# A change to a kernel

A Trainium2 kernel in raw Bass. Each change is traced through the code before it is run; then its result is given, and at the end why.

## The inputs

From the reference program:

~~~python
kernel_name = 'mk_xattn_ffn_d2_seqx_r8_3f48c3'
~~~

The reference program's inputs, by name, type and shape:

~~~text
x: float32 [16, 64, 512]
ctx_4096: float32 [16, 64, 512]
L0_ffn_U1: float32 [512, 128]
L0_ffn_V1: float32 [128, 2752]
L0_ffn_U2: float32 [1376, 128]
L0_ffn_V2: float32 [128, 512]
L0_ffn_b1: float32 [2752]
L0_ffn_b2: float32 [512]
L1_xattn_Wq: float32 [1536, 512]
L1_xattn_Wk: float32 [384, 512]
L1_xattn_Wv: float32 [384, 512]
L1_xattn_Wo: float32 [512, 1536]
L1_ffn_gate_w: float32 [16, 512]
L1_ffn_bias: float32 [16]
L1_ffn_Wg: float32 [16, 256, 512]
L1_ffn_Wu: float32 [16, 256, 512]
L1_ffn_Wd: float32 [16, 512, 256]
L1_ffn_Sg: float32 [256, 512]
L1_ffn_Su: float32 [256, 512]
L1_ffn_Sd: float32 [512, 256]
~~~

## The kernel

This version passes the check below. Parts that the changes do not touch are left out, as marked.

~~~python
from contextlib import ExitStack
import concourse.bass as bass
from concourse import mybir
F32 = mybir.dt.float32
BF16 = mybir.dt.bfloat16
I32 = mybir.dt.int32
U32 = mybir.dt.uint32
ALU = mybir.AluOpType
ACT = mybir.ActivationFunctionType
AX_X = mybir.AxisListType.X
P = 128
QD = 32
B, S, D = 16, 64, 512
T = B * S
J = T // P
KC = D // P
DH = 8
RANK, INTER = 128, 1376
NF = -(-INTER // P)
LASTF = INTER - (NF - 1) * P
G, HG, HD = 4, 4, 96
NQT = G * 3
E, I, TOPK = 16, 256, 4
EW = (KC + I // P) * D
ENTRIES = 48
TILES = T * TOPK // P + E - 1
RING = 4
PIECES = EW // D
EARLY = 4
TURNED = 5
WARM = 8
EPS = 1e-5
SCALE = float(HD) ** -0.5
def build(nc, x_d, ctx_d, ctxT_d, cst_d, u1_d, v1_d, u2_d, v2_d, b1_d, b2_d,
          wq_d, wk_d, wv_d, wo_d, gw_d, gb_d, we_d, ws_d, free_d, out_d):
    slot_d = nc.dram_tensor("slot_rows", ((P + 1) * P, D), F32, kind="Internal").ap()
    quads_d = slot_d.rearrange("(c a j) (b e) -> c b j a e", a=4, j=QD, b=4)
    zrow_d = nc.dram_tensor("second_norm_rows", (2, P, D), F32, kind="Internal").ap()
    zquad_d = zrow_d.rearrange("n (a j) (b e) -> n b j a e", a=4, b=4)
    prob_d = nc.dram_tensor("probabilities", (2, P, D), F32, kind="Internal").ap()
    pquad_d = prob_d.rearrange("n (a j) (b e) -> n b j a e", a=4, b=4)
    id_d = nc.dram_tensor("slots", (P, 2 * P), F32, kind="Internal").ap()
    with ExitStack() as stack:
        def sb(name, shape, dt=F32):
            return stack.enter_context(nc.sbuf_tensor(name, shape, dt))
        def sem(name):
            return stack.enter_context(nc.semaphore(name))
# ... lines 48 to 53 left out
        rq = sb("rq", [P, 8192])
        kv = sb("kv", [P, 14336])
        zrow = sb("zrow", [P, 2, D])
        ident, blk8 = (cst[:, i * P:(i + 1) * P] for i in range(2))
# ... lines 58 to 63 left out
        tokid = cst[:, c0 + 144:c0 + 153]
        part = cst[:, c0 + 144:c0 + 145]
        landed = cst[:, c0 + 153:c0 + 154]
        part4 = cst[:, c0 + 154:c0 + 155]
# ... lines 68 to 95 left out
        wv = rq[:, 5632:5632 + KC * G * HD].rearrange("p (k m) -> p k m", k=KC)
        kT = kv[:, 0:8192].rearrange("p (g b s) -> p g b s", g=G, b=B)
        v = kv[:, 8192:14336].rearrange("p (b c) -> p b c", b=B)
        ering = kv[:, 0:RING * EW]
        wsh = r1[:, 0:EW]
        zs = r1[:, 3072:3072 + J * I].rearrange("p (a n) -> p a n", a=J // 2)
        shg = [rq[:, 2048:2560], rq[:, 3072:3584]]
        graw = kv[:, 8192:8192 + EARLY * D].rearrange("p (j d) -> p j d", j=EARLY)
        xrow = rq[:, 0:1024].rearrange("p (n d) -> p n d", n=2)
        xT = rq[:, 1024:2048].rearrange("p (n c) -> p n c", n=2)
# ... lines 106 to 112 left out
        nmz = sb("nmz", [P, J])
        zquad = sb("zquad", [P, D])
        gw = sb("gw", [P, KC, E])
        gb = sb("gb", [P, E])
# ... lines 117 to 157 left out
        ringi = sb("ringi", [P, E], I32)
        late = sb("late", [P, D])
        idrow = late[:, 0:2 * P].rearrange("p (a c) -> p a c", c=2)
        ids = sb("ids", [P, P + 1], I32)
        wts = sb("wts", [P, P + 1])
        sidx = sb("sidx", [P, 4], I32)
        blank = rq[:, 7168:8192]
        ps = stack.enter_context(nc.psum_tensor("ps", [P, 8, 512], F32))
        nE = tb[:, 0, :]
        s_cst = sem("identity_and_blocks_loaded")
        s_tables = sem("count_constants_loaded")
        s_c = [sem(f"context_rows_loaded{j}") for j in range(J)]
        s_x = [sem(f"x_rows_loaded{j}") for j in range(J)]
        s_wk = sem("wk_loaded")
        s_wv = [sem(f"wv_loaded{i}") for i in range(2)]
        s_ct0 = [sem(f"first_ctxT_loaded{i}") for i in range(2)]
        s_ct = [sem(f"ctxT_loaded{h}") for h in range(J // 2)]
        s_ffw = sem("ffn_weights_loaded")
        s_small = sem("gate_weights_loaded")
        s_wq = sem("wq_loaded")
        s_wo = [sem(f"wo_loaded{i}") for i in range(2)]
        s_wkv2 = sem("wk_wv_loaded_again")
        s_ws = sem("shared_weights_loaded")
        s_ms = sem("memsets_done")
        s_idz = sem("slots_freed")
        s_pad = sem("free_rows_zeroed")
        chain_v = sem("vector_chain")
        chain_p = sem("pool_chain")
        s_stat = sem("stats_done")
        s_rstd = sem("rstd_done")
        s_ncm = sem("ctx_negmax_done")
        s_nmr = sem("x_shift_done")
        s_ek = sem("exp_k_done")
        s_eq = sem("exp_q_done")
        s_tr = sem("transposes_done")
        s_trc = sem("transposes_copied")
        s_kvs = sem("kvs_done")
        s_kvm = sem("kvs_masked")
        s_a = sem("first_attention_done")
        s_qt = sem("exp_q_turned")
        s_rec = sem("q_sums_inverted")
# ... lines 199 to 209 left out
        s_prc = sem("kv_projection_copied")
        s_pt = sem("rank_in_done")
        s_ptc = sem("rank_in_copied")
        s_gu = sem("ffn_gate_up_done")
        s_sil = sem("ffn_silu_done")
        s_act = sem("ffn_act_done")
        s_oz = sem("rank_out_done")
        s_ozc = sem("rank_out_copied")
        s_fo = sem("ffn_rows_done")
        s_x2 = sem("x2_done")
        s_q = sem("q_done")
        s_qca = sem("q_copied_act")
        s_qcv = sem("q_copied_dve")
        s_s = sem("scores_done")
        s_snm = sem("score_negmax_done")
        s_p = sem("exp_done")
        s_pn = sem("probs_done")
        s_pst = [sem(f"probs_stored{i}") for i in range(2)]
        s_pld = sem("probs_loaded")
        s_ptt = sem("probs_turned")
        s_o = sem("pv_done")
        s_oc = sem("pv_copied")
        s_op = sem("o_projection_done")
        s_x3 = sem("x3_done")
        s_fill = sem("slot_rows_zeroed")
        s_zs = [sem(f"rows_placed{k}") for k in range(TOPK)]
        s_cb = sem("counters_ready")
        s_mk = sem("expert_mask_done")
        s_top = sem("first_token_sorted")
        s_front = sem("front_experts_ready")
        s_free = sem("free_column_done")
        s_sl = sem("slots_done")
        s_sc = [sem(f"ids_scattered{k}") for k in range(TOPK)]
        s_tabl = sem("load_table_done")
        s_tabc = sem("table_columns_done")
        s_tabt = sem("table_columns_transposed")
        s_tab = sem("tables_done")
# ... lines 247 to 280 left out
        def unit():
            return ("kv", fill.pop(0))
        prog += [("a_stat", 0), ("a_prep", 0), ("a_stat", 1), ("kv_half",), ("a_t", 0), unit(), ("a_prep", 1), unit(),
                 ("a_q", 0), ("a_stat", 2), ("a_kvs", 0), ("a_t", 1), ("a_prep", 2), unit(), ("a_q", 1), ("a_stat", 3)]
# ... lines 285 to 307 left out
        for h in range(2):
            beside = {0: [(1, 6), (1, 7)], 1: [(2, j) for j in range(4)]}[h]
            for c in range(NF):
# ... lines 311 to 325 left out
                if h == 1 and c in (6, 8, 10):
                    prog.append(("ln_t", 2, c // 2 - 3))
            prog.append(unit() if h == 0 else ("kv", lat_units[0][0]))
            prog += [("f_z", h, NF - 1), ("f_oz", h)]
            if h == 1:
                prog.append(("kv", lat_units[0][1]))
            if h == 0:
                prog.append(("f_in", 1))
# ... lines 334 to 336 left out
        for i, u in enumerate(lat_units[0][2:]):
            if i < 4:
                prog.append(("ln_stat", 2, 4 + i))
            prog.append(("kv", u))
            if i < 4:
                prog.append(("ln_z", 2, 4 + i))
# ... lines 343 to 347 left out
        NU = 2 * B
        turned_of = ((10, 1, "ln_z"), (11, 0, "ln_t"), (11, 2, "ln_m0"), (11, 1, "ln_m1"), (12, 2, "ln_m2"), (12, 1, "ln_m3"),
                     (13, 1, "gate"), (14, 1, "place"))
        WAY = [((7, 0, "op0"), (9, 0, "op1"), (9, 1, "ln_stat")) + turned_of,
               ((7, 0, "op0"), (8, 0, "op1"), (9, 1, "ln_stat")) + turned_of,
               ((6, 0, "op0"), (7, 0, "opm"), (8, 0, "op1"), (8, 1, "ln_stat"), (9, 1, "ln_z"), (10, 2, "ln_t"),
                (10, 1, "gate"), (11, 1, "place")),
               ((6, 0, "op0"), (7, 0, "op1"), (7, 1, "ln_stat"), (8, 1, "ln_z"), (9, 2, "ln_t"), (9, 1, "gate"),
                (10, 1, "place"))]
        def way(n, place):
            here = [("ln_m", 3, j, int(what[4])) if what[:4] == "ln_m" else (what, 3, j) if what[:3] == "ln_" else (what, j)
                    for j in range(J) for off, at, what in WAY[(j >= 4) + (j >= 5) + (j >= 6)]
                    if at == place and n == 4 * j + off + ((j, what) == (0, "place"))]
            prog.extend(sorted(here, key=lambda step: ("ln_z", "ln_stat").index(step[0]) if step[0] in ("ln_z", "ln_stat") else 2))
        BESIDE = {25: (0,), 29: (1,), 32: (2,)}
        since = len(prog)
        for n in range(NU + 1):
            if n < NU:
                prog.append(("s", n))
            prog += [("gate_v", step[1]) for step in prog[since:] if step[0] == "gate"]
            since = len(prog)
            if 2 <= n <= NU:
# ... lines 370 to 372 left out
            if n < len(lat_units[1]):
                prog.append(("kv", lat_units[1][n]))
            for j in BESIDE.get(n, ()):
                prog.append(("sh_gu", j))
# ... lines 377 to 388 left out
            if n == 14:
                prog.append(("front",))
        prog += [("sh_gu", 3), ("pv", NU - 1), ("ln_t", 3, J - 2), ("op0", J - 1), ("gate", J - 2), ("gate_v", J - 2)]
        prog += [("sh_silu", a) for a in range(EARLY // 2)]
        prog += [("op1", J - 1), ("ln_stat", 3, J - 1), ("place", J - 2), ("sh_gu", 4), ("ln_z", 3, J - 1), ("sh_d", 0),
                 ("ln_t", 3, J - 1), ("sh_d", 1), ("gate", J - 1), ("gate_v", J - 1), ("sh_gu", 5), ("place", J - 1),
                 ("count",), ("route", 0), ("sh_gu", 6), ("route", 1), ("sh_d", 2), ("sh_d", 3), ("sh_gu", 7), ("tables",),
                 ("sh_d", 4), ("sh_d", 5), ("sh_d", 6), ("sh_d", 7)]
        def off_pe(layer, j):
            return layer == 2 or layer == 3 and j < TURNED
        def order(kinds):
            return {step: i for i, step in enumerate(p for p in prog if p[0] in kinds and not (p[0] == "ln_t" and off_pe(*p[1:3])))}
        TRN = {step: i for i, step in enumerate(p for p in prog if p in order(("a_t", "ln_t", "gate", "front", "place", "count"))
                                                or p == ("t", NU - 1))}
        KVN = order(("kv",))
        LNN = order(("ln_z",))
        STN = order(("a_stat", "ln_stat"))
        block = stack.enter_context(nc.Block())
        def halves(unit):
            return slice(S * unit[-1], S * unit[-1] + S)
        def load_expert(sp, expert, at, landed):
            for c in range(PIECES):
                sp.dma_start(ering[:, bass.ds(at + c * D, D)],
                             we_d[bass.ds(expert, 1), :, c * D:(c + 1) * D].rearrange("a p n -> (a p) n")).then_inc(landed, 16)
        def load_block(eng, block_of, par, landed, parts=range(4)):
            for b in parts:
                eng.dma_start(xrow[b * QD:(b + 1) * QD, par, :].rearrange("p (a e) -> p a e", a=4),
                              quads_d[bass.ds(block_of, 1), b, :, :, :].rearrange("x j a e -> (x j) a e")).then_inc(landed, 16)
        def load_first_block(eng):
            for b in range(4):
                eng.dma_start(xrow[b * QD:(b + 1) * QD, 0, :].rearrange("p (a e) -> p a e", a=4),
                              quads_d[0, b, :, :, :]).then_inc(s_gx[0], 16)
        RANK_IN = (6, 2)
        EARLY_KV = len(ctx_units) + len(lat_units[0])
        def kv_bank(n):
            return ps[:, {12: 7, 13: 7, 14: 7, 15: 2}.get(n, 6 + n % 2 if n < EARLY_KV else 7), :]
        def shared_bank(i):
            return ps[:, (4 if i < J - 2 else 2) + i % 2, :]
        def shared_down(j):
            return ps[:, (6 if j < J - 2 else 0) + j % 2, :]
        @block.sync
        def _(sp):
            def load_wo(i):
                sp.dma_start(wo[:, 6 * i:6 * i + 6, :], wo_d.rearrange("p (m d) -> p m d", m=NQT)[:, 6 * i:6 * i + 6, :])\
                    .then_inc(s_wo[i], 16)
# ... lines 434 to 450 left out
            sp.dma_start(gb[:, :], gb_d.to_broadcast((P, E))).then_inc(s_small, 16)
            sp.dma_start(late[:, 0:2 * P], cst_d[:, 2 * P:4 * P]).then_inc(s_tables, 16)
            sp.dma_start(cst[:, 2 * P:], cst_d[:, 4 * P:]).then_inc(s_tables, 16)
            sp.wait_ge(s_ms, 2)
# ... lines 455 to 468 left out
            def turn_rows(j):
                sp.wait_ge(s_z, LNN[("ln_z", 2, j)] + 1)
                sp.dma_start(zrow_d[j % 2], zrow[:, LNN[("ln_z", 2, j)] % 2, :]).then_inc(s_zst[j % 2], 16)
                if j:
                    sp.wait_ge(s_zt2, j)
                sp.wait_ge(s_zst[j % 2], 16 * (j // 2 + 1))
                for b in range(4):
                    sp.dma_start(zquad[b * QD:(b + 1) * QD, :].rearrange("p (a e) -> p a e", a=4),
                                 zquad_d[j % 2, b, :, :, :]).then_inc(s_zld, 16)
            for j in range(4):
                turn_rows(j)
            sp.wait_ge(s_fo, J)
            sp.wait_ge(s_xb, J)
            sp.wait_ge(s_act, 2 * NF)
            sp.dma_start(wk2, wk_d.rearrange("p (k m) -> p k m", k=KC)).then_inc(s_wkv2, 16)
            sp.dma_start(wv2, wv_d.rearrange("p (k m) -> p k m", k=KC)).then_inc(s_wkv2, 16)
            for j in range(4, J):
                turn_rows(j)
            load_wo(0)
            sp.wait_ge(s_cb, 1)
            for n in range(NU - 1):
                if n == len(lat_units[1]):
                    sp.wait_ge(s_pr, len(KVN))
                    load_wo(1)
                sp.wait_ge(s_pn, n + 1)
                sp.dma_start(prob_d[n % 2], prob[:, n % 2].rearrange("p b u i -> p (b u i)")).then_inc(s_pst[n % 2], 16)
                if n:
                    sp.wait_ge(s_ptt, n)
                sp.wait_ge(s_pst[n % 2], 16 * (n // 2 + 1))
                for b in range(4):
                    sp.dma_start(late[b * QD:(b + 1) * QD, :].rearrange("p (a e) -> p a e", a=4),
                                 pquad_d[n % 2, b, :, :, :]).then_inc(s_pld, 16)
            sp.wait_ge(s_front, 1)
            front_of = [sp.value_load(fronti[0:1, i:i + 1], min_val=0, max_val=E - 1) for i in range(2)]
            sp.wait_ge(s_s, NU)
            for i in range(2):
                load_expert(sp, front_of[i], i * EW, s_wdma[i])
            for k in range(TOPK):
                sp.wait_ge(s_zs[k], 16 * J)
            load_first_block(sp)
            for i in range(2):
                sp.wait_ge(s_wdma[i], 16 * PIECES)
                sp.sem_inc(s_w, 1)
            sp.wait_ge(s_tab, 1)
            load_block(sp, sp.value_load(tab[0:1, 1:2], min_val=0, max_val=P), 1, s_gx[1], range(2))
            for j in range(J):
                sp.wait_ge(s_x4, j + 1)
                sp.dma_start(out_d[j * P:(j + 1) * P, :], xr[:, j, :]).then_inc(s_out, 16)
            sp.wait_ge(s_tabl, 1)
            loads = sp.value_load(head[0:1, 2:3], min_val=TOPK, max_val=E)
# ... lines 519 to 527 left out
        def _(pool):
            def link(ins, n=[0]):
                n[0] += 1
                ins.then_inc(chain_p, 1)
                pool.wait_ge(chain_p, n[0])
# ... lines 533 to 538 left out
            def root(col):
                stats[0] += 1
                pool.wait_ge(s_stat, stats[0])
                link(pool.tensor_scalar(ve[:, col:col + 1], mv[:, col, 1:2], EPS, None, ALU.add))
                pool.tensor_tensor(rstd[:, col:col + 1], ve[:, col:col + 1], half[:, :], ALU.pow).then_inc(s_rstd, 1)
            def place_ids(j):
                for k in range(TOPK):
                    if j:
                        pool.wait_ge(s_sc[k], 16 * j)
                    pool.indirect_dma_start(
                        out=id_d.rearrange("a (b c) -> (a b) c", c=2),
                        out_offset=bass.IndirectOffsetOnAxis(ap=sloti[:, j, k:k + 1], axis=0),
                        in_=tokw[:, j, k, :], in_offset=None).then_inc(s_sc[k], 16)
            for step in prog:
                if step[0] == "a_stat":
                    root(step[1])
                elif step == ("f_in", 0):
                    pool.wait_ge(s_tables, 32)
                    pool.tensor_copy(counters[:, :], late[:, 0:2 * P]).then_inc(s_cb, 1)
                elif step[0] == "x1":
                    j = step[1]
# ... lines 560 to 613 left out
            def rows_before(i):
                return pool.value_load(tab[3:4, bass.ds(i, 1)], min_val=16, max_val=8 * TILES + 16)
            tail = pool.value_load(head[0:1, 4:5], min_val=28, max_val=TILES - 3)
            for i in range(4):
                add_rows(i, i % 2, (None, 16, 16, 32)[i])
            for first, end in ((4, 12), (12, 24), (24, tail)):
                with pool.Fori(first, end, 2) as n:
                    for i, par in ((n, 0), (n + 1, 1)):
                        add_rows(i, par, rows_before(i))
                if first < 24:
                    pool.drain()
            for i in range(4):
                add_rows(tail + i, i % 2, rows_before(tail + i), i >= 2)
            pool.wait_ge(s_ys[0], 8 * tail + 32)
            pool.wait_ge(s_ys[1], 8 * tail + 32)
        @block.scalar
        def _(act):
            act.dma_start(ctxT[:, 0:2, 0:256], ctxT_d[:, 0:2, 0:256]).then_inc(s_ct0[0], 16)
            act.dma_start(ctxT[:, 2:4, 0:256], ctxT_d[:, 2:4, 0:256]).then_inc(s_ct0[1], 16)
            act.dma_start(wv[:, 2:4, :], wv_d.rearrange("p (k m) -> p k m", k=KC)[:, 2:4, :]).then_inc(s_wv[1], 16)
            act.dma_start(ctxT[:, :, 256:512], ctxT_d[:, :, 256:512]).then_inc(s_ct[1], 16)
            act.dma_start(wk, wk_d.rearrange("p (k m) -> p k m", k=KC)).then_inc(s_wk, 16)
            act.wait_ge(s_ms, 2)
            act.activation(ssum[:, 0, :], zero[:, 0:4], ACT.Exp)
            def copied(step, dst):
                n = TRN[step]
                act.wait_ge(s_tr, n + 1)
                act.copy(dst, ps[:, n % 2, :] if len(dst.shape) == 2 else
                         ps[:, n % 2, :].rearrange("p (k t) -> p k t", k=KC)).then_inc(s_trc, 1)
            for step in prog:
                kind = step[0]
                if kind == "a_prep":
                    j = step[1]
                    act.wait_ge(s_c[j], 16)
                    act.wait_ge(s_ncm, j + 1)
                    if j >= 2:
                        act.wait_ge(s_tr, TRN[("a_t", j - 2)] + 1)
                    act.activation(ek[:, j % 2, :].rearrange("p (c b i) -> p b c i", c=KC, b=4),
                                   crow[:, j, :].rearrange("p (b c i) -> p b c i", b=4, c=KC), ACT.Exp, bias=ncm[:, j:j + 1],
                                   accum_out=ksum[:, j:j + 1]).then_inc(s_ek, 1)
                elif kind == "a_q":
                    j = step[1]
                    act.wait_ge(s_x[j], 16)
# ... lines 657 to 675 left out
                elif kind == "ln_m":
# ... lines 677 to 681 left out
                    for q in range(4):
                        ins = act.copy(zT[q * QD:(q + 1) * QD, :, j * P + a * QD:j * P + (a + 1) * QD],
                                       zquad[a * QD:(a + 1) * QD, :].rearrange("p (k f) -> p k f", k=KC)
                                       [:, :, q * QD:(q + 1) * QD])
                    ins.then_inc(s_zm, 1)
                elif kind == "ln_t" and not off_pe(*step[1:]):
                    copied(step, zT[:, :, step[2] * P:(step[2] + 1) * P])
                elif kind == "kv":
                    unit = step[1]
                    n = KVN[step]
                    bank = kv_bank(n)
                    act.wait_ge(s_pr, n + 1)
                    if unit[0] == "k":
                        _, t, h, _ = unit
                        bs = slice(8 * h, 8 * h + 8)
                        act.copy(kT[0:HD, t, bs, halves(unit)],
                                 bank[0:HD, :].rearrange("p (b s) -> p b s", b=8))
# ... lines 699 to 713 left out
                        act.wait_ge(s_ffw, 6 * 16)
                    if n >= 2:
                        act.wait_ge(s_act, n - 1)
                    act.wait_ge(s_gu, n + 1)
                    act.activation(hs[0:m, n % 2, :], ps[0:m, 2 + n % 2, :], ACT.Silu,
                                   bias=b1[0:m, c:c + 1]).then_inc(s_sil, 1)
                elif kind == "f_oz":
                    act.wait_ge(s_oz, step[1] + 1)
                    act.copy(oz, ps[:, 6, :]).then_inc(s_ozc, 1)
                elif kind == "q":
                    _, q, g = step
                    if q == 1 and g == 0:
                        act.wait_ge(s_fill, 5 * 16)
                    act.wait_ge(s_q, 4 * q + g + 1)
                    act.copy(qT[0:HD, q % 2, :, 4 * g:4 * g + 3, :].rearrange("p b h s -> p h b s"),
                             ps[0:HD, 4:6, :].rearrange("p a b -> p (a b)")[:, 0:768]
                             .rearrange("p (h b s) -> p h b s", h=3, b=4)).then_inc(s_qca, 1)
                    if (q, g) == (3, G - 1):
                        act.dma_start(wsh, ws_d).then_inc(s_ws, 16)
                elif step == ("t", NU - 1):
                    act.wait_ge(s_o, NU - 2)
                    copied(step, probT[:, (NU - 1) % 2, :])
                elif kind == "s":
                    n = step[1]
                    act.wait_ge(s_snm, n + 1)
                    if n >= 2:
                        act.wait_ge(s_pst[n % 2], 16 * (n // 2))
                    for u in range(4):
                        e = act.activation(prob[:, n % 2, :, u, :] if n < NU - 1 else
                                           prob_last[:, u, :].rearrange("p (b i) -> p b i", b=4),
                                           ps[:, 2 + n % 2, u * P:(u + 1) * P].rearrange("p (b i) -> p b i", b=4), ACT.Exp,
                                           bias=snm[:, n % 4, u:u + 1], scale=SCALE,
                                           accum_out=ssum[:, n % 4, u:u + 1])
                    e.then_inc(s_p, 1)
                elif kind == "pv":
                    n = step[1]
                    b, hf = divmod(n, 2)
                    j = b // 2
                    side = slice(S * (b % 2), S * (b % 2) + S)
                    act.wait_ge(s_o, n + 1)
                    if j >= 2 and b % 2 == 0 and hf == 0:
                        act.wait_ge(s_op, j - 1)
                    src = ps[:, 6, :].rearrange("p (g h q) -> p g h q", g=2, h=HG)
                    dst = oT[:, j % 2, 6 * hf:6 * hf + 6, side].rearrange("p (g t) q -> p g t q", g=2)
                    for g in range(2):
                        act.copy(dst[0:HD, g, :, :], src[0:HD, g, 0:3, :])
                    for t in range(3):
                        c = act.copy(dst[HD:P, :, t, :], src[32 * t:32 * t + 32, :, 3, :])
                    c.then_inc(s_oc, 1)
                elif kind == "gate":
                    j = step[1]
                    n = TRN[step]
                    act.wait_ge(s_tr, n + 1)
# ... lines 767 to 798 left out
            def z_copy(i, par):
                act.wait_ge(s_tz, i + 1)
                act.copy(zgT[:, par, :], ps[:, 2 + par, 0:I]).then_inc(s_tzc, 1)
            def silu(i, par):
                act.wait_ge(s_eg, i + 1)
                act.activation(sg[:, par, :], ps[:, 4 + par, 0:I], ACT.Silu).then_inc(s_esil, 1)
            def x_load(i, par):
                block_of = act.value_load(tab[0:1, bass.ds(i, 1)], min_val=0, max_val=P)
                act.wait_ge(s_txc, i - 1)
                load_block(act, block_of, par, s_gx[par])
# ... lines 809 to 814 left out
            def act_step(i, par, more=True):
                z_copy(i - 1, 1 - par)
                if more:
                    x_load(i + 3, 1 - par)
                silu(i, par)
# ... lines 820 to 842 left out
        def _(dve):
            count = [0]
            def link(ins):
                count[0] += 1
                ins.then_inc(chain_v, 1)
                dve.wait_ge(chain_v, count[0])
            def probs(n):
                dve.wait_ge(s_p, n + 1)
                link(dve.reciprocal(srs[:, n % 4, :], ssum[:, n % 4, :]))
                if n == NU - 1:
                    dve.tensor_tensor(prob_last, prob_last,
                                      srs[:, n % 4, :].rearrange("p (u a) -> p u a", a=1).to_broadcast((P, 4, P)),
                                      ALU.mult).then_inc(s_pn, 1)
                    return
                dve.tensor_tensor(prob[:, n % 2], prob[:, n % 2],
                                  srs[:, n % 4, :].rearrange("p (b u i) -> p b u i", b=1, i=1).to_broadcast((P, 4, 4, QD)),
                                  ALU.mult).then_inc(s_pn, 1)
            def pick(row, j, to):
                link(dve.tensor_tensor(ohs[:, :, :], onehot[:, j, :, :],
                                       row.rearrange("p (a e) -> p a e", a=1).to_broadcast((P, TOPK, E)), ALU.mult))
                link(dve.tensor_reduce(to, ohs[:, :, :], AX_X, ALU.add))
# ... lines 864 to 867 left out
            def chosen(to, row, op, key, values):
                link(dve.scalar_tensor_tensor(hit, row, key, values, op, ALU.mult))
                return dve.tensor_reduce(to, hit, AX_X, ALU.add)
            def route_loads():
                dve.wait_ge(s_trc, TRN[("count",)] + 1)
# ... lines 873 to 888 left out
            def route_columns():
# ... lines 890 to 893 left out
                link(dve.tensor_tensor(eu, endT, used, ALU.mult))
                link(dve.tensor_scalar(behind, part, endT[:, E - 1:E], None, ALU.is_ge))
                link(chosen(cols[:, 0:1], startT, ALU.is_le, part, skip))
                link(dve.tensor_scalar(cols[:, 0:1], cols[:, 0:1], part, float(P), ALU.add, ALU.min))
                link(dve.scalar_tensor_tensor(cols[:, 0:1], behind, float(P), cols[:, 0:1], ALU.mult, ALU.max))
                link(chosen(cols[:, 1:2], startT, ALU.is_le, part, used))
                link(dve.tensor_scalar(order, cols[:, 1:2], -1.0, None, ALU.add))
                link(chosen(cols[:, 2:3], iota16, ALU.is_equal, order, ringo))
                link(chosen(cols[:, 3:4], startT, ALU.is_equal, part, used))
                link(dve.tensor_tensor(cols[:, 3:4], cols[:, 3:4], behind, ALU.max))
                link(dve.tensor_scalar(cols[:, 3:4], cols[:, 3:4], 16.0, landed, ALU.mult, ALU.add))
                link(chosen(cols[:, 4:5], ordx, ALU.is_equal, part, ue))
                chosen(cols[:, 5:6], ordx, ALU.is_equal, part4, eu).then_inc(s_tabc, 1)
            def turn(i, par):
                dve.wait_ge(s_gx[par], i * 32 + (64 if par == 0 else 32))
                if not isinstance(i, int) or i >= 2:
                    dve.wait_ge(s_eg, i - 1)
                dve.transpose(xT[:, par, :].rearrange("p (k a j) -> p a k j", k=KC, a=4),
                              xrow[:, par, :].rearrange("p (a k i) -> p a k i", a=4, k=KC)).then_inc(s_txc, 1)
            def assign(j):
                link(dve.tensor_tensor(onehot[:, j, :, :],
                                       idxf[:, 0:TOPK].rearrange("p (k a) -> p k a", a=1).to_broadcast((P, TOPK, E)),
                                       erow[:, :].rearrange("p (a e) -> p a e", a=1).to_broadcast((P, TOPK, E)),
                                       ALU.is_equal))
                link(dve.tensor_reduce(chosen_mask[:, :], onehot[:, j, :, :].rearrange("p k e -> p e k"), AX_X, ALU.add))
                dve.tensor_copy(mask[:, j, :], chosen_mask[:, :])
                dve.tensor_tensor(mcum[:, j + 1, :], mcum[:, j, :], chosen_mask[:, :], ALU.add).then_inc(s_mk, 1)
                link(dve.tensor_reduce(wsum[:, :], top8[:, 0:TOPK], AX_X, ALU.add))
                link(dve.tensor_scalar(wsum[:, :], wsum[:, :], 1e-20, None, ALU.add))
                link(dve.reciprocal(wsum[:, :], wsum[:, :]))
                link(dve.tensor_scalar(tokw[:, j, :, 1], top8[:, 0:TOPK], wsum[:, 0:1], None, ALU.mult))
            def stat(col, src):
                link(dve.bn_stats(st[:, col % 2, :], src))
                dve.bn_aggr(mv[:, col, :], st[:, col % 2, :]).then_inc(s_stat, 1)
            for step in prog:
# ... lines 929 to 998 left out
                elif kind == "ln_t" and step[1] == 3 and step[2] < TURNED:
                    j = step[2]
                    dve.wait_ge(s_z, LNN[("ln_z", 3, j)] + 1)
                    if j:
                        dve.wait_ge(s_zm, 4 * j)
                    dve.transpose(zquad[:, :], zrow[:, LNN[("ln_z", 3, j)] % 2, :]).then_inc(s_zb, 1)
                elif kind == "ln_t" and step[1] == 2:
                    j = step[2]
                    dve.wait_ge(s_zld, 64 * (j + 1))
                    dve.wait_ge(s_pt, j // 4 + 1)
                    dve.transpose(zT[:, :, j * P:(j + 1) * P].rearrange("p k (a j) -> p a k j", a=4),
                                  zquad[:, :].rearrange("p (a k i) -> p a k i", a=4, k=KC)).then_inc(s_zt2, 1)
                elif kind == "f_gu":
                    _, h, c = step
# ... lines 1013 to 1028 left out
                    dve.wait_ge(s_q, 4 * q + g + 1)
                    for t in range(3):
                        c = dve.tensor_copy(qT[32 * t:32 * t + 32, q % 2, :, 4 * g + 3, :],
                                            ps[HD:P, 4 + t // 2, 256 * (t % 2):256 * (t % 2) + 256]
                                            .rearrange("p (b s) -> p b s", b=4))
                    c.then_inc(s_qcv, 1)
                elif kind == "s":
                    n = step[1]
                    dve.wait_ge(s_s, n + 1)
                    if n >= 4:
                        dve.wait_ge(s_p, n - 3)
                    link(dve.tensor_reduce(smx[:, n % 4, :], ps[:, 2 + n % 2, :].rearrange("p (u s) -> p u s", u=4),
                                           AX_X, ALU.max))
                    dve.tensor_scalar(snm[:, n % 4, :], smx[:, n % 4, :], -SCALE, None, ALU.mult).then_inc(s_snm, 1)
                elif kind == "pn":
                    probs(step[1])
                elif kind == "t" and step[1] < NU - 1:
                    n = step[1]
                    dve.wait_ge(s_pld, 64 * (n + 1))
                    if n >= 2:
                        dve.wait_ge(s_o, n - 1)
                    dve.transpose(probT[:, n % 2, :].rearrange("p (u a j) -> p a u j", u=4, a=4),
                                  late[:, :].rearrange("p (a u i) -> p a u i", a=4, u=4)).then_inc(s_ptt, 1)
                elif kind == "op1":
                    j = step[1]
                    dve.wait_ge(s_op, j + 1)
                    dve.tensor_tensor(xr[:, j, :], ps[:, 7, :], xr[:, j, :], ALU.add).then_inc(s_x3, 1)
                elif kind == "gate_v":
                    j = step[1]
                    if j == 0:
                        dve.wait_ge(s_small, 32)
                        dve.wait_ge(s_tables, 32)
                        dve.wait_ge(s_ms, 3)
                        link(dve.tensor_copy(tokw[:, :, :, 0],
                                             tokid[:, 0:J].rearrange("p (j a) -> p j a", a=1).to_broadcast((P, J, TOPK))))
                        link(dve.tensor_copy(ids[:, P:P + 1], tokid[:, J:J + 1]))
                        link(dve.tensor_copy(ringi[:, :], ringo))
                        link(dve.memset(one, 1.0))
                        link(dve.memset(skip[:, 0:1], 0.0))
                        dve.memset(wts[:, P:P + 1], 0.0).then_inc(s_free, 1)
                    dve.wait_ge(s_trc, TRN[("gate", j)] + 1)
                    link(dve.tensor_scalar(gsc[:, 1, :], gsc[:, 0, :], 1.0, None, ALU.add))
                    link(dve.reciprocal(gsc[:, 2, :], gsc[:, 1, :]))
# ... lines 1072 to 1123 left out
            def mul(i, par):
                dve.wait_ge(s_esil, i + 1)
                dve.tensor_tensor(zg[:, par, :], ps[:, 4 + par, I:2 * I], sg[:, par, :], ALU.mult).then_inc(s_ez, 1)
            def column(i):
                return dve.value_load(tab[0:1, bass.ds(i, 1)], min_val=0, max_val=P)
            def y_copy(i, par, last=False):
                col = column(i)
                dve.wait_ge(s_ed, i + 2)
                if not last and (not isinstance(i, int) or i >= 2):
                    dve.wait_ge(s_ys[par], i * 8 if par == 0 else i * 8 - 8)
                dve.tensor_scalar(ylast[:, par, :] if last else yrow[:, par, :], ps[:, 6 + par, :], wts[:, bass.ds(col, 1)], None,
                                  ALU.mult).then_inc(s_yc, 1)
# ... lines 1136 to 1159 left out
        def _(pe):
# ... lines 1161 to 1163 left out
            def context_loaded(j):
                if j < 2:
                    for i in range(2):
                        pe.wait_ge(s_ct0[i], 16)
                else:
                    pe.wait_ge(s_ct[j // 2], 16)
            def tbank(step):
                n = TRN[step]
                if n >= 2:
                    pe.wait_ge(s_trc, n - 1)
                return ps[:, n % 2, :]
            def transposes(bank, src, n):
                for c in range(n):
                    mm = pe.transpose(bank[:, c * P:(c + 1) * P], src[:, c * P:(c + 1) * P], ident)
                return mm
            def normed(layer, j):
                if layer == 3 and j < TURNED:
                    pe.wait_ge(s_zm, 4 * j + 4)
                elif layer == 2:
                    pe.wait_ge(s_zt2, j + 1)
                else:
                    pe.wait_ge(s_trc, TRN[("ln_t", layer, j)] + 1)
            def dense(out, lhs, rhs, n):
                for k in range(n):
                    mm = pe.matmul(out, lhs(k), rhs(k), start=(k == 0), stop=(k == n - 1))
                return mm
            def shared_act(j, c):
                at = (2 * c + j % 2) * P
                return zs[:, j // 2, at:at + P]
            def out_part(kind, j):
                cuts = (0, 4, 8, NQT) if j == 5 else (0, NQT // 2, NQT // 2, NQT)
                i = ("op0", "opm", "op1").index(kind)
                return range(cuts[i], cuts[i + 1])
            def half_unit(j, i):
                for k in (2 * i, 2 * i + 1):
                    mm = pe.matmul(kv_bank(j)[:, 0:G * HD], ctxT[:, k, j * P:(j + 1) * P], wv[:, k, :],
                                   start=(k == 0), stop=(k == KC - 1))
                return mm
            for step in prog:
                kind = step[0]
# ... lines 1204 to 1355 left out
                elif kind == "pv":
                    n = step[1]
                    b, hf = divmod(n, 2)
                    if n < NU - 1:
                        pe.wait_ge(s_ptt, n + 1)
                    else:
                        pe.wait_ge(s_trc, TRN[("t", n)] + 1)
# ... lines 1363 to 1369 left out
                elif kind in ("op0", "opm", "op1"):
# ... lines 1371 to 1382 left out
                    if kind == "op1":
                        mm.then_inc(s_op, 1)
                elif kind == "gate":
                    j = step[1]
                    normed(3, j)
# ... lines 1388 to 1391 left out
                    j = step[1]
                    pe.wait_ge(s_mk, j + 1)
                    if j == 0:
                        pe.wait_ge(s_ms, 3)
                        pe.wait_ge(s_cb, 1)
                    bank = tbank(step)
                    pe.matmul(bank[:, 0:E], tri, mask[:, j, :], start=True, stop=False)
                    pe.matmul(bank[:, 0:E], ones, mcum[:, j, :], start=False, stop=True).then_inc(s_tr, 1)
                elif kind == "front":
                    pe.wait_ge(s_top, 1)
                    pe.matmul(tbank(step)[:, 0:2], ident[:, 0:1].to_broadcast((P, P)), idxf[:, 0:2],
                              start=True, stop=True).then_inc(s_tr, 1)
                elif kind == "count":
                    pe.wait_ge(s_mk, J)
                    pe.matmul(tbank(step)[:, 0:E], ones, mcum[:, J, :], start=True, stop=True).then_inc(s_tr, 1)
                elif kind == "sh_gu":
                    i = step[1]
                    a, hf = divmod(i, 2)
                    if i == 0:
                        pe.wait_ge(s_ws, 16)
                        pe.wait_ge(s_qca, 4 * G)
                        pe.wait_ge(s_qcv, 4 * G)
                    if 2 <= i < EARLY + 2:
                        pe.wait_ge(s_hraw, i - 1)
                    if i == J - 2:
                        pe.wait_ge(s_p, NU)
                    normed(3, 2 * a)
                    normed(3, 2 * a + 1)
                    for c in range(2):
                        at = (2 * hf + c) * P
                        mm = dense(shared_bank(i)[:, c * 2 * P:(c + 1) * 2 * P], lambda k: wsh[:, k * D + at:k * D + at + P],
                                   lambda k: zT[:, k, 2 * a * P:2 * (a + 1) * P], KC)
                    mm.then_inc(s_hg, 1)
                elif kind == "tables":
                    pe.wait_ge(s_tabc, 1)
                    pe.wait_ge(s_trc, len(TRN))
                    pe.matmul(ps[0:6, 1, 0:ENTRIES], cols[:, :], ident[:, 0:ENTRIES], start=True, stop=True).then_inc(s_tabt, 1)
                elif kind == "sh_d" and step[1] < J - 1:
                    j = step[1]
                    pe.wait_ge(s_hz, j // 2 + 1)
                    if j == 0:
                        pe.wait_ge(s_oc, NU)
                        pe.wait_ge(s_x3, J)
                    if 2 <= j < J - 2:
                        pe.wait_ge(s_x4, j - 1)
                    if j == J - 2:
                        pe.wait_ge(s_trc, len(TRN))
                    dense(shared_down(j), lambda c: shared_act(j, c),
                          lambda c: wsh[:, (KC + c) * D:(KC + c + 1) * D], I // P).then_inc(s_hd, 1)
            def last_down():
                j = J - 1
                dense(shared_down(j), lambda c: shared_act(j, c),
                      lambda c: wsh[:, (KC + c) * D:(KC + c + 1) * D], I // P).then_inc(s_hd, 1)
            def up(sem, value):
                if not isinstance(value, int) or value > 0:
                    pe.wait_ge(sem, value)
            def slot_of(i):
                return pe.value_load(tab[2:3, bass.ds(i, 1)], min_val=0, max_val=(RING - 1) * EW)
            def load_of(i):
                return pe.value_load(tab[1:2, bass.ds(i, 1)], min_val=1, max_val=E)
            def gate_up(i, par, load, at):
                pe.wait_ge(s_w, load)
                pe.wait_ge(s_txc, i + 1)
                up(s_ez, i - 1)
                dense(ps[:, 4 + par, :], lambda k: xT[:, par, k * P:(k + 1) * P],
                      lambda k: ering[:, bass.ds(at + k * D, D)], KC).then_inc(s_eg, 1)
            def act_in(i, par, copied):
                pe.wait_ge(s_ez, i + 1)
                up(s_tzc, copied)
                transposes(ps[:, 2 + par, :], zg[:, par, :], I // P).then_inc(s_tz, 1)
            def down(i, par, copied, at):
                pe.wait_ge(s_tzc, i + 1)
                up(s_yc, copied)
                dense(ps[:, 6 + par, :], lambda c: zgT[:, par, c * P:(c + 1) * P],
                      lambda c: ering[:, bass.ds(at + (KC + c) * D, D)], I // P).then_inc(s_ed, 1)
# ... lines 1467 to 1470 left out
            def pe_step(i, par, copied=None):
                old = slot_of(i - 2)
                load, at = load_of(i), slot_of(i)
                down(i - 2, par, i - 3 if copied is None else copied, old)
                act_in(i - 1, 1 - par, i - 2)
                gate_up(i, par, load, at)
# ... lines 1477 to 1485 left out
            pe.wait_ge(s_x4, J)
            down(0, 0, 0, old)
            pe.wait_ge(s_idl, 16)
            for c in range(2):
# ... lines 1490 to 1498 left out
            old, load, at = slot_of(tail + 1), load_of(tail + 3), slot_of(tail + 3)
            down(tail + 1, 1, tail, old)
            act_in(tail + 2, 0, tail + 1)
            gate_up(tail + 3, 1, load, at)
            old = slot_of(tail + 2)
            down(tail + 2, 0, tail + 1, old)
            act_in(tail + 3, 1, tail + 2)
            down(tail + 3, 1, tail + 2, at)
_INS = ["x", "ctx", "ctxT", "consts", "U1", "V1", "U2", "V2", "b1", "b2", "Wq", "Wk", "Wv", "Wo",
        "gate", "bias", "experts", "shared", "free_slots"]
def kernel(**inputs):
    import numpy as np
# ... lines 1511 to 1515 left out
    def chunks(w):
        n = w.shape[0] // P
        return np.ascontiguousarray(w.reshape(n, P, -1).transpose(1, 0, 2).reshape(P, -1))
    def quads(w):
        return np.ascontiguousarray(w.reshape(4, KC, QD, -1).transpose(0, 2, 1, 3).reshape(P, -1))
    order = []
    for g in range(G):
# ... lines 1523 to 1550 left out
    def expert(g, u, d, quads=False):
        gu = np.concatenate([g.T, u.T], axis=1)
        if quads:
            gu = gu.reshape(4, KC, QD, 2 * I).transpose(1, 0, 2, 3)
        gu = gu.reshape(KC, P, 2 * I)
        return np.concatenate([gu.transpose(1, 0, 2).reshape(P, -1), chunks(d.T)], axis=1)
    host = {
        "x": a["x"].reshape(T, D), "ctx": ctx,
# ... lines 1559 to 1563 left out
        "Wv": quads(a["L1_xattn_Wv"].T), "Wo": chunks(a["L1_xattn_Wo"].T[order]),
        "gate": chunks(a["L1_ffn_gate_w"].T), "bias": a["L1_ffn_bias"].reshape(1, E),
        "experts": np.stack([expert(a["L1_ffn_Wg"][e], a["L1_ffn_Wu"][e], a["L1_ffn_Wd"][e], True) for e in range(E)]),
        "free_slots": free.reshape(P, 2 * P),
# ... lines 1568 to 1571 left out
    for name in _INS:
        arr = np.ascontiguousarray(host[name])
        arrays[f"in_{name}"] = arr
        args.append(nc.dram_tensor(f"in_{name}", arr.shape, _mybir.dt.from_np(arr.dtype), kind="ExternalInput").ap())
    out = nc.dram_tensor("out", (T + P, D), F32, kind="ExternalOutput").ap()
    build(nc, *args, out)
    r = run(nc, [arrays], core_ids=[0])
    return r.results[0]["out"][:T].reshape(B, S, D)
~~~

## The check

Each version is built for the chip and then run in the instruction-level simulator with its race detector on. The run must end, and the outputs must be finite and agree with the reference within bounds. A version can fail by a data race, a semaphore race, a deadlock, NaN or inf, wrong values, a read of memory that it has not written, or a refusal by the build. The simulator fills memory that was never written with NaN and refuses most reads of bytes that still belong to an earlier tile. The race detector takes semaphore waits and drains, with what follows from them, as order. Queue order serves between TensorE's matmuls and transposes, except in the row-tile case below; on another engine it does not order a compute instruction's write after an earlier compute instruction's read, whatever the distance. It also counts as data races, when nothing orders them, two engines on one PSUM bank and 32-partition quadrant, reads included; two matmuls from different row tiles of one tiling mode into one bank and quadrant; and two Pool instructions in which different Q7 cores both read or both write the same 16 partitions, the cores being counted from each operand's start partition. A wait on an engine's compute instruction covers its earlier compute instructions. Most reads of SBUF or PSUM bytes last written under another tensor's name are refused, padding included.

## Change 1, to the kernel above

~~~diff
--- before.py
+++ after.py
@@ -177,7 +177,7 @@
         s_wq = sem("wq_loaded")
         s_wo = [sem(f"wo_loaded{i}") for i in range(2)]
         s_wkv2 = sem("wk_wv_loaded_again")
-        s_ws = sem("shared_weights_loaded")
+        s_ws = [sem(f"shared_{part}_loaded") for part in ("gate", "up", "down")]
         s_ms = sem("memsets_done")
         s_idz = sem("slots_freed")
         s_pad = sem("free_rows_zeroed")
@@ -225,7 +225,7 @@
         s_p = sem("exp_done")
         s_pn = sem("probs_done")
         s_pst = [sem(f"probs_stored{i}") for i in range(2)]
-        s_pld = sem("probs_loaded")
+        s_pld = [sem(f"probs_loaded{i}") for i in range(2)]
         s_ptt = sem("probs_turned")
         s_o = sem("pv_done")
         s_oc = sem("pv_copied")
@@ -406,6 +406,10 @@
         block = stack.enter_context(nc.Block())
         def halves(unit):
             return slice(S * unit[-1], S * unit[-1] + S)
+        def staged(n):
+            if n % 2 == 0:
+                return late[:, :]
+            return zquad[:, :] if n < 9 else kv[:, 8192:8192 + D] if n < 21 else kv[:, 10496:10496 + D]
         def load_expert(sp, expert, at, landed):
             for c in range(PIECES):
                 sp.dma_start(ering[:, bass.ds(at + c * D, D)],
@@ -492,12 +496,12 @@
                     load_wo(1)
                 sp.wait_ge(s_pn, n + 1)
                 sp.dma_start(prob_d[n % 2], prob[:, n % 2].rearrange("p b u i -> p (b u i)")).then_inc(s_pst[n % 2], 16)
-                if n:
-                    sp.wait_ge(s_ptt, n)
+                if n >= 2:
+                    sp.wait_ge(s_ptt, n - 1)
                 sp.wait_ge(s_pst[n % 2], 16 * (n // 2 + 1))
                 for b in range(4):
-                    sp.dma_start(late[b * QD:(b + 1) * QD, :].rearrange("p (a e) -> p a e", a=4),
-                                 pquad_d[n % 2, b, :, :, :]).then_inc(s_pld, 16)
+                    sp.dma_start(staged(n)[b * QD:(b + 1) * QD, :].rearrange("p (a e) -> p a e", a=4),
+                                 pquad_d[n % 2, b, :, :, :]).then_inc(s_pld[n % 2], 16)
             sp.wait_ge(s_front, 1)
             front_of = [sp.value_load(fronti[0:1, i:i + 1], min_val=0, max_val=E - 1) for i in range(2)]
             sp.wait_ge(s_s, NU)
@@ -635,6 +639,13 @@
             act.dma_start(wk, wk_d.rearrange("p (k m) -> p k m", k=KC)).then_inc(s_wk, 16)
             act.wait_ge(s_ms, 2)
             act.activation(ssum[:, 0, :], zero[:, 0:4], ACT.Exp)
+            def load_shared(part):
+                if part < 2:
+                    gu = slice(part * I, part * I + I)
+                    act.dma_start(wsh[:, 0:KC * D].rearrange("p (k n) -> p k n", k=KC)[:, :, gu],
+                                  ws_d[:, 0:KC * D].rearrange("p (k n) -> p k n", k=KC)[:, :, gu]).then_inc(s_ws[part], 16)
+                else:
+                    act.dma_start(wsh[:, KC * D:], ws_d[:, KC * D:]).then_inc(s_ws[2], 16)
             def copied(step, dst):
                 n = TRN[step]
                 act.wait_ge(s_tr, n + 1)
@@ -729,7 +740,7 @@
                              ps[0:HD, 4:6, :].rearrange("p a b -> p (a b)")[:, 0:768]
                              .rearrange("p (h b s) -> p h b s", h=3, b=4)).then_inc(s_qca, 1)
                     if (q, g) == (3, G - 1):
-                        act.dma_start(wsh, ws_d).then_inc(s_ws, 16)
+                        load_shared(0)
                 elif step == ("t", NU - 1):
                     act.wait_ge(s_o, NU - 2)
                     copied(step, probT[:, (NU - 1) % 2, :])
@@ -745,6 +756,8 @@
                                            bias=snm[:, n % 4, u:u + 1], scale=SCALE,
                                            accum_out=ssum[:, n % 4, u:u + 1])
                     e.then_inc(s_p, 1)
+                    if n in (25, 28):
+                        load_shared((n - 22) // 3)
                 elif kind == "pv":
                     n = step[1]
                     b, hf = divmod(n, 2)
@@ -1044,11 +1057,11 @@
                     probs(step[1])
                 elif kind == "t" and step[1] < NU - 1:
                     n = step[1]
-                    dve.wait_ge(s_pld, 64 * (n + 1))
+                    dve.wait_ge(s_pld[n % 2], 64 * (n // 2 + 1))
                     if n >= 2:
                         dve.wait_ge(s_o, n - 1)
                     dve.transpose(probT[:, n % 2, :].rearrange("p (u a j) -> p a u j", u=4, a=4),
-                                  late[:, :].rearrange("p (a u i) -> p a u i", a=4, u=4)).then_inc(s_ptt, 1)
+                                  staged(n).rearrange("p (a u i) -> p a u i", a=4, u=4)).then_inc(s_ptt, 1)
                 elif kind == "op1":
                     j = step[1]
                     dve.wait_ge(s_op, j + 1)
@@ -1407,8 +1420,9 @@
                 elif kind == "sh_gu":
                     i = step[1]
                     a, hf = divmod(i, 2)
+                    if i < 2:
+                        pe.wait_ge(s_ws[i], 16)
                     if i == 0:
-                        pe.wait_ge(s_ws, 16)
                         pe.wait_ge(s_qca, 4 * G)
                         pe.wait_ge(s_qcv, 4 * G)
                     if 2 <= i < EARLY + 2:
@@ -1430,6 +1444,7 @@
                     j = step[1]
                     pe.wait_ge(s_hz, j // 2 + 1)
                     if j == 0:
+                        pe.wait_ge(s_ws[2], 16)
                         pe.wait_ge(s_oc, NU)
                         pe.wait_ge(s_x3, J)
                     if 2 <= j < J - 2:
~~~

### Trace

1. The hunks, in order.
- `s_ws`: one semaphore becomes three (gate, up, down).
- `s_pld`: one becomes two, by parity of n.
- `staged(n)`: even n gives `late`; odd n gives `zquad` for 1 to 7, `kv[:, 8192:8704]` for 9 to 19, `kv[:, 10496:11008]` for 21 to 29.
- SP loop: the wait `s_ptt >= n` from n=1 becomes `s_ptt >= n - 1` from n=2; the load targets `staged(n)` and `s_pld[n % 2]`.
- ScalarE: `load_shared(part)`; part 0 after q (3, 3), parts 1 and 2 after the exps of steps 25 and 28.
- VectorE `t`: waits on `s_pld[n % 2]`, reads `staged(n)`.
- TensorE: `sh_gu` 0 and 1 wait on `s_ws[i]`; `sh_d` 0 waits on `s_ws[2]`.

2. Is `s_pld[n % 2]` counted right? Each load gives 4 × 16 = 64. t(0) waits for 64 on semaphore 0, t(1) for 64 on semaphore 1, t(15) for 64 × 8 = 512 on semaphore 1 (loads 1, 3, ..., 15), t(30) for 1024 on semaphore 0 (loads 0, 2, ..., 30). The Trainium skill's DMA page warns that two DMAs in flight on one semaphore can meet a count early. Here load n is issued only after `s_ptt >= n - 1`, so t(n-2) has finished and load n-2 had posted in full. Only load n is in flight on its semaphore, and t(n) waits for all four of its parts.

3. Can a load overwrite a staging buffer still being read? For even n the last reader of `late` is t(n-2), the (n-1)th increment of `s_ptt`; n=2 waits for 1, n=16 for 15, n=30 for 29. The same count serves odd n inside one region. n=0 on `late` follows `sp.wait_ge(s_cb, 1)`, after Pool's copy of the constants.

4. n=1 writes `zquad`, last used by the layer 2 turn. SP's `turn_rows(7)` waits only for `s_zt2 >= 7`, so does transpose (2, 7) still read it? Before load 1 SP waits `s_pn >= 2`, an increment of VectorE's probs(1). A wait on an engine's compute instruction covers its earlier compute instructions, so it covers `("ln_t", 2, 7)` if that precedes pn(1). The printed layer 2 steps stand before the n loop, and `way` adds only layer 3; the exact line of (2, 7) is left out.

5. `zquad` is next written by `ln_t` (3, 0): `turned_of` has (11, 0, "ln_t"), so n=11 for j=0. t(7) reads `zquad` on VectorE too, and queue order does not cover a write after a read there. pv(30) has to come by step 32, with pv(31) after the loop, so pv(n-2) belongs to step n and t(7) to about step 9. Between it and step 11 the `s` step runs `link(dve.tensor_reduce(smx...))`, which waits on `chain_v`; that wait covers t(7). t(7) itself waited for load 7. The threshold of 9 keeps t(9) out of `zquad`.

6. n=9 writes `kv[:, 8192:8704]`, which is `v`. With 384 columns per batch this is batch 0 (8192 to 8576) and part of batch 1. Their readers are pv(0) to pv(3). SP waits `s_ptt >= 8`, so t(7) has run; t(7) waited `s_o >= 6`, so pv(0) to pv(5) are done. Copies into those batches precede the pv that read them.

7. n=21 writes 10496 to 11008. 10496 - 8192 = 2304 = 6 × 384, so batches 6 and 7, read by pv(12) to pv(15). `s_ptt >= 20` means t(19), which waited `s_o >= 18`: pv(0) to pv(17) are done.

8. `graw` lies at 8192 to 10240, and its part 0 equals the region of n = 9 to 19. Its writer needs the sums of `sh_gu` 0, placed at n=25. By then TensorE has passed pv(22) or so, hence `s_ptt >= 23`; t(19) is finished before `s_hg` rises. The other region begins above 10240, so `graw` never meets it.

9. The expert ring: slots 0 and 1 occupy 0 to 6144, below both regions. Slots 2 and 3 (6144 to 12288) do cover them. Their loads are left out, but printed SP code first waits for every `s_x4`; those follow the shared down products, whose first waits `s_oc >= NU`. That follows pv(29), hence t(29). Whether there are other views of `kv`, `prob_last` perhaps among them, is not printed.

10. The two DRAM buffers: store n overwrites `prob_d[n % 2]`, read by load n-2. Before, iteration n-1 had waited `s_ptt >= n - 1`, so t(n-2) and its load were done. Now iteration n-1 gives only `s_ptt >= n - 2`, that is t(n-3). Is load n-2 ordered before store n? SP still waits `s_pn >= n + 1`. If t(n-2) precedes pn(n) on VectorE, its wait on `s_pld` for load n-2 comes before that increment. For n=2: t(0) belongs to step 2 and pn(2) would come after s(2), most likely in step 3 as pn(n-1). The lines holding `pn` and `t` are left out. With t(n-2) in step n and pn lagging s by a step, the order holds.

11. `prob` itself: ScalarE's exp n waits `s_pst[n % 2] >= 16 * (n // 2)`, so store n-2 has finished. `probT` keeps its `s_o` wait. Both are unchanged.

12. Shared weights: `wsh` has four rows of 512 in its first 2048 columns. Part 0 fills columns 0 to 255 of each, part 1 fills 256 to 511, and part 2 fills 2048 to 3072. `sh_gu` 0 has hf=0 and at = 0, 128: part 0 only. `sh_gu` 1 has at = 256, 384: part 1. Later `sh_gu` follow both waits on TensorE. `sh_d` reads from `KC * D`, part 2, after `s_ws[2]`. (25-22)//3 = 1 and (28-22)//3 = 2, so each part is issued once.

13. Could this hang? `sh_gu` 1 stands at step 29 and needs exp(25); `sh_d` 0 comes after the loop and needs exp(28). Of TensorE's steps, both exps depend on earlier ones only. The SP change only loosens a wait. Delaying parts 1 and 2 moves them later on ScalarE, so the order against old readers of `r1` stays. The DMA patterns have at most three dimensions. Three more semaphores are a small growth.

14. Weighing. The riskiest new access is store n into `prob_d[n % 2]` beside load n-2, closed by `sp.wait_ge(s_pn, n + 1)` given the step order that pv and the `n < 9` threshold point to. The reused parts of `v` are closed by `dve.wait_ge(s_o, n - 1)` through `s_ptt`. No certain fault appears; the forecast is a pass, with a data race as the remaining risk.

Verdict before the run: it passes the check (chance of passing: 80 in 100).

### Result

The version passed the check. It also gave the right result on a Trainium2 chip.

## Why change 1 passed

A near version failed with a semaphore race:

~~~text
SemaphoreRace: Activation (I-2430) increments semaphore 133:shared_weights_loaded from 16 to 32 and is not ordered after PE (I-5853)'s wait for it >= 16, which can be met by Activation (I-2367) (incremented it to 16) and also by this update: on hardware the wait may pass after either.
~~~

From that version to this one:

~~~diff
--- before.py
+++ after.py
@@ -178,5 +178,5 @@
         s_wo = [sem(f"wo_loaded{i}") for i in range(2)]
         s_wkv2 = sem("wk_wv_loaded_again")
-        s_ws = sem("shared_weights_loaded")
+        s_ws = [sem(f"shared_{part}_loaded") for part in ("gate", "up", "down")]
         s_ms = sem("memsets_done")
         s_idz = sem("slots_freed")
@@ -644,7 +644,7 @@
                     gu = slice(part * I, part * I + I)
                     act.dma_start(wsh[:, 0:KC * D].rearrange("p (k n) -> p k n", k=KC)[:, :, gu],
-                                  ws_d[:, 0:KC * D].rearrange("p (k n) -> p k n", k=KC)[:, :, gu]).then_inc(s_ws, 16)
+                                  ws_d[:, 0:KC * D].rearrange("p (k n) -> p k n", k=KC)[:, :, gu]).then_inc(s_ws[part], 16)
                 else:
-                    act.dma_start(wsh[:, KC * D:], ws_d[:, KC * D:]).then_inc(s_ws, 16)
+                    act.dma_start(wsh[:, KC * D:], ws_d[:, KC * D:]).then_inc(s_ws[2], 16)
             def copied(step, dst):
                 n = TRN[step]
@@ -1422,5 +1422,5 @@
                     a, hf = divmod(i, 2)
                     if i < 2:
-                        pe.wait_ge(s_ws, 16 * (i + 1))
+                        pe.wait_ge(s_ws[i], 16)
                     if i == 0:
                         pe.wait_ge(s_qca, 4 * G)
@@ -1445,5 +1445,5 @@
                     pe.wait_ge(s_hz, j // 2 + 1)
                     if j == 0:
-                        pe.wait_ge(s_ws, 48)
+                        pe.wait_ge(s_ws[2], 16)
                         pe.wait_ge(s_oc, NU)
                         pe.wait_ge(s_x3, J)
~~~

The near version differs in one thing: its three shared-weight loads all increment a single `s_ws`, and TensorE waits for `16 * (i + 1)` and then 48. Its message says the wait for 16 can be met by the first Activation increment and also by the one that raises the semaphore from 16 to 32, because that second increment is not ordered after the wait; nor is it ordered after the increment that the wait counts, which would also have made it safe. Nothing makes ScalarE's `load_shared(1)`, issued after the exps of step 25, follow TensorE's `pe.wait_ge(s_ws, ...)` in `sh_gu` 0, or the completion of the first load.

The Trainium skill's DMA page gives the hardware reason. A semaphore counts up to 16 engines that finish independently, so with two DMAs in flight on one semaphore a count can be reached before the first has fully landed. `sh_gu` 0 could then multiply with gate columns still missing.

In this version each part has its own semaphore: `.then_inc(s_ws[part], 16)` and `.then_inc(s_ws[2], 16)`, met by `pe.wait_ge(s_ws[i], 16)` and `pe.wait_ge(s_ws[2], 16)`. Each receives one load, so 16 can only mean that this load landed.

The split of `s_pld` by parity serves the same end: load n-2 is finished before load n starts, by `sp.wait_ge(s_ptt, n - 1)`.

The trace in hindsight. The forecast was right. The near fault is met by step 1, which notes that one semaphore becomes three, and by step 12, which matches each part to its readers ("each part is issued once"), though neither names the hazard of a shared count there; step 2 states that rule for `s_pld`.

Steps 4, 5, 8 and 10 rest on left-out lines: the place of `("ln_t", 2, 7)`, of `pn` and `t` in the loop, and of the `graw` writer. Step 9 leaves the ring loads unseen. The pass settles, for the simulator's detector, step 10's doubt about store n beside load n-2 and step 4's about `zquad`. The chip run gave the right result once, which shows no ordering by itself.

To carry over. When one DMA load is split into several with separate waits, check whether a later part's increment is ordered after the earlier part's wait or after the increments that this wait counts; if it is ordered after neither, order it so, wait once for the total of all parts, or give the parts separate semaphores, as the Trainium skill's DMA page says for loads in flight together.
